# A change to a kernel

A Trainium2 kernel in raw Bass for eight cores. Each change is traced through the code before it is run; then its result is given, and at the end why.

## The inputs

From the reference program:

~~~python
kernel_name = 'mk_seq_postln_d1_jaxref_1024_1cb6d5'
def setup_inputs(seed: int = 0):
    np.random.seed(seed)
    _w = jnp.asarray
    def _L0_attn_setup():
        import jax, jax.numpy as jnp
        import numpy as np
        NUM_HEADS = 16
        key = jax.random.key(seed)
        kx, kq, kk, kv = jax.random.split(key, 4)
        N, S, D = (2, 4096, 1024)
        scale = 1.0 / np.sqrt(D)
        x = jax.random.normal(kx, (N, S, D), dtype=jnp.float32)
        Wq = jax.random.normal(kq, (D, D), dtype=jnp.float32) * scale
        Wk = jax.random.normal(kk, (D, D), dtype=jnp.float32) * scale
        Wv = jax.random.normal(kv, (D, D), dtype=jnp.float32) * scale
        return {'x': x, 'Wq': Wq, 'Wk': Wk, 'Wv': Wv}
    _L0_attn_in = _L0_attn_setup()
    def _L0_ffn_setup():
        import jax, jax.numpy as jnp
        import numpy as np
        HIDDEN = 1024
        NUM_EXPERTS = 16
        TOP_K = 6
        EPS = 1e-10
        key = jax.random.key(seed)
        k1, k2, k3, k4 = jax.random.split(key, 4)
        tokens = jax.random.normal(k1, (4, 2048, HIDDEN), dtype=jnp.float32)
        bound = 1.0 / np.sqrt(HIDDEN)
        router_w = jax.random.uniform(k2, (NUM_EXPERTS, HIDDEN), jnp.float32, -bound, bound)
        router_b = jax.random.uniform(k3, (NUM_EXPERTS,), jnp.float32, -bound, bound)
        expert_w = jax.random.normal(k4, (NUM_EXPERTS, HIDDEN, HIDDEN), dtype=jnp.float32) / np.sqrt(HIDDEN)
        return {'tokens': tokens, 'router_w': router_w, 'router_b': router_b, 'expert_w': expert_w}
    _L0_ffn_in = _L0_ffn_setup()
    _d = {
        "L0_attn_x": _L0_attn_in["x"],
        "L0_attn_Wq": _L0_attn_in["Wq"],
        "L0_attn_Wk": _L0_attn_in["Wk"],
        "L0_attn_Wv": _L0_attn_in["Wv"],
        "L0_ffn_router_w": _L0_ffn_in["router_w"],
        "L0_ffn_router_b": _L0_ffn_in["router_b"],
        "L0_ffn_expert_w": _L0_ffn_in["expert_w"],
    }
    _x0 = _d["L0_attn_x"]
    _d["L0_attn_x"] = jax.random.normal(jax.random.fold_in(jax.random.key(seed), 1), (4, 4096, 1024), dtype=_x0.dtype)
    del _x0
    return _d
~~~

## The kernel

This version passes the check below.

~~~python
import numpy as np
import ml_dtypes
import concourse.bass as bass
import concourse.mybir as mybir
from concourse.bass_utils import run_bass_kernel_spmd
dt = mybir.dt
AF = mybir.ActivationFunctionType
ALU = mybir.AluOpType
AX = mybir.AxisListType
BF16 = ml_dtypes.bfloat16
D = 1024
SQ = 4096
TOK = 2048
NE = 16
CH = 8
NPAIR = 8
NSEC = SQ // 512
NKC = SQ // 128
NQB = TOK // 256
NT = TOK // 128
WPB = NKC // 2
NWIN = NPAIR * NQB * WPB
EPS_LN = 1e-5
EPS_MOE = 1e-10
VW = 66
RING = 6
MM512 = 216.0
class Line:
    def __init__(self, sem):
        self.sem = sem
        self.n = 0
        self.fns = []
        self.passed = {}
    def do(self, fn):
        self.fns.append(fn)
    def tick(self, fn):
        self.n += 1
        self.fns.append(lambda e: fn(e).then_inc(self.sem, 1))
        return (self.sem, self.n)
    def wait(self, token):
        if token is None:
            return
        sem, v = token
        if self.passed.get(id(sem), 0) >= v:
            return
        self.passed[id(sem)] = v
        self.fns.append(lambda e: e.wait_ge(sem, v))
def build():
    nc = bass.Bass("TRN2", target_bir_lowering=False)
    d_xs = nc.dram_tensor("xs", [NSEC, 128, 4096], dt.float32, kind="ExternalInput").ap()
    d_xtm = nc.dram_tensor("xtm", [TOK, D], dt.float32, kind="ExternalInput").ap()
    d_wp = nc.dram_tensor("wp", [NPAIR, 128, 3072], dt.float32, kind="ExternalInput").ap()
    d_rw = nc.dram_tensor("rw", [128, CH * NE], dt.float32, kind="ExternalInput").ap()
    d_rb = nc.dram_tensor("rb", [128, 2 * NE], dt.float32, kind="ExternalInput").ap()
    d_ew = nc.dram_tensor("ew", [NE, 128, CH * D], dt.float32, kind="ExternalInput").ap()
    d_idb = nc.dram_tensor("idb", [128, 128], dt.bfloat16, kind="ExternalInput").ap()
    d_y = nc.dram_tensor("y", [TOK, D], dt.float32, kind="ExternalOutput").ap()
    cms = []
    def alloc(name, shape, dtype, psum=False):
        cm = nc.psum_tensor(name, shape, dtype) if psum else nc.sbuf_tensor(name, shape, dtype)
        cms.append(cm)
        return cm.__enter__()
    def mksem(name):
        cm = nc.semaphore(name)
        cms.append(cm)
        return cm.__enter__()
    idb = alloc("s_idb", [128, 128], dt.bfloat16)
    rwb = alloc("s_rwb", [128, CH * NE], dt.bfloat16)
    rb2 = alloc("s_rb2", [128, 2 * NE], dt.float32)
    XT = alloc("s_XT", [128, NSEC * 4096], dt.bfloat16)
    ACC = alloc("s_ACC", [128, NT * D], dt.float32)
    KV = alloc("s_KV", [128, 2 * (SQ + NKC * 2 * VW + TOK)], dt.bfloat16)
    WP = alloc("s_WP", [128, 2 * 3072], dt.bfloat16)
    PR = alloc("s_PR", [128, RING * 1024], dt.bfloat16)
    X1B = alloc("s_X1B", [128, 2 * D], dt.bfloat16)
    OB = alloc("s_OB", [128, 2 * 264], dt.float32)
    TMP = alloc("s_TMP", [128, 256], dt.float32)
    RZ = alloc("s_RZ", [128, 4], dt.float32)
    GT = alloc("s_GT", [128, NT * NE], dt.float32)
    EP2 = alloc("s_EP2", [128, NT], dt.float32)
    ST = alloc("s_ST", [128, 12], dt.float32)
    MV = alloc("s_MV", [128, NT * 2], dt.float32)
    LV = alloc("s_LV", [128, NT], dt.float32)
    RS = alloc("s_RS", [128, NT], dt.float32)
    LG = alloc("s_LG", [128, 32], dt.float32)
    EX = alloc("s_EX", [128, 32], dt.float32)
    SL = alloc("s_SL", [128, 32], dt.float32)
    M8 = alloc("s_M8", [128, 16], dt.float32)
    SM = alloc("s_SM", [128, 20], dt.float32)
    PS = alloc("s_PS", [128, 4096], dt.float32, psum=True)
    def bank(i, w=512):
        return PS[:, i * 512: i * 512 + w]
    def kt_buf(c):
        return KV[:, (c % 2) * SQ: (c % 2 + 1) * SQ]
    VOFF = 2 * SQ
    VSZ = NKC * 2 * VW
    def v_buf(c):
        return KV[:, VOFF + (c % 2) * VSZ: VOFF + (c % 2 + 1) * VSZ]
    QOFF = VOFF + 2 * VSZ
    def q_buf(c):
        return KV[:, QOFF + (c % 2) * TOK: QOFF + (c % 2 + 1) * TOK]
    def w_buf(c, m):
        o = (c % 2) * 3072 + m * 1024
        return WP[:, o: o + 1024]
    def xsec(s):
        return XT[:, s * 4096: (s + 1) * 4096]
    def acc(t, lo=0, hi=D):
        return ACC[:, t * D + lo: t * D + hi]
    X1T = XT[:, 0:NT * D]
    EWB = [XT[:, 16384:24576], XT[:, 24576:32768], KV[:, 0:8192], KV[:, 8192:16384]]
    gC = mksem("gC")
    gX = [mksem(f"gX{s}") for s in range(NSEC)]
    gW = [mksem("gW0"), mksem("gW1")]
    gE = [mksem(f"gE{i}") for i in range(4)]
    yA = [mksem(f"yA{i}") for i in range(NQB)]
    yO = mksem("yO")
    T = Line(mksem("tS"))
    V = Line(mksem("vS"))
    S = Line(mksem("sS"))
    G = Line(mksem("pS"))
    Y = Line(mksem("yS"))
    def load(line, dst, src, sem):
        line.do(lambda e: e.dma_start(out=dst, in_=src).then_inc(sem, 16))
    def vdrain():
        V.do(lambda v: v.drain())
    w_tok = {}
    x_tok = {}
    def load_w(c, gate=None):
        G.wait(gate)
        load(G, WP[:, (c % 2) * 3072: (c % 2 + 1) * 3072], d_wp[c], gW[c % 2])
        w_tok[c] = (gW[c % 2], 16 * (c // 2 + 1))
    load_w(0)
    for s in range(NSEC):
        load(G, xsec(s), d_xs[s], gX[s])
        x_tok[s] = (gX[s], 16)
    load_w(1)
    load(G, rwb[:, :], d_rw, gC)
    load(G, idb[:, :], d_idb, gC)
    load(G, rb2[:, :], d_rb, gC)
    const_tok = (gC, 48)
    x0_tok = {}
    Y.wait(x_tok[NSEC - 2])
    for t in range(NT):
        load(Y, acc(t), d_xtm[t * 128:(t + 1) * 128, :], yA[t // 2])
        x0_tok[t // 2] = (yA[t // 2], 32)
    V.do(lambda v: v.memset(KV[:, VOFF:VOFF + 2 * VSZ], 1.0))
    vdrain()
    free = {b: [] for b in range(8)}
    fill_banks = [[4, 5, 7]]
    fu = [0]
    k_tok, q_tok, v_tok = {}, {}, {}
    unfinished = [False]
    def claim(b):
        for tok in free[b]:
            T.wait(tok)
    def fill_bank():
        b = fill_banks[0][fu[0] % len(fill_banks[0])]
        fu[0] += 1
        claim(b)
        return b
    def unit_kq(c, s, m):
        b = fill_bank()
        T.wait(w_tok[c])
        T.wait(x_tok[s])
        for dc in range(CH):
            def mm(t, dc=dc):
                return t.matmul(bank(b), w_buf(c, m)[:, dc * 128:(dc + 1) * 128],
                                xsec(s)[:, dc * 512:(dc + 1) * 512],
                                start=(dc == 0), stop=(dc == CH - 1))
            unfinished[0] = dc < CH - 1
            if dc < CH - 1:
                T.do(mm)
            else:
                done = T.tick(mm)
            if dc < CH - 1:
                yield MM512
        V.wait(done)
        dst = (kt_buf(c) if m == 0 else q_buf(c))[:, s * 512:(s + 1) * 512]
        tok = V.tick(lambda v: v.tensor_copy(dst, bank(b)))
        free[b] = [tok]
        (k_tok if m == 0 else q_tok)[(c, s)] = tok
        yield MM512
    def unit_v(c, s):
        b = fill_bank()
        T.wait(w_tok[c])
        T.wait(x_tok[s])
        for tt in range(4):
            for dc in range(CH):
                def mm(t, dc=dc, tt=tt):
                    return t.matmul(
                        PS[:, b * 512 + tt * 128: b * 512 + (tt + 1) * 128],
                        xsec(s)[:, dc * 512 + tt * 128: dc * 512 + (tt + 1) * 128],
                        w_buf(c, 2)[:, dc * 128:(dc + 1) * 128],
                        start=(dc == 0), stop=(dc == CH - 1))
                if (tt, dc) != (3, CH - 1):
                    T.do(mm)
                else:
                    done = T.tick(mm)
                unfinished[0] = (tt, dc) != (3, CH - 1)
                if dc % 4 == 3 and unfinished[0]:
                    yield MM512
        V.wait(done)
        dst = v_buf(c).rearrange("p (k h w) -> p k h w", h=2, w=VW)[:, s * 4:(s + 1) * 4, :, 0:64]
        src = bank(b).rearrange("p (k h w) -> p k h w", h=2, w=64)
        tok = V.tick(lambda v: v.tensor_copy(dst, src))
        free[b] = [tok]
        v_tok[(c, s)] = tok
        yield MM512
    def run(unit):
        for _ in unit:
            pass
    act = {}
    pending = []
    credit = [0.0]
    def fill(ns):
        credit[0] = min(credit[0] + ns, 5 * MM512)
        while pending and credit[0] >= MM512 / 2:
            cost = next(pending[0], None)
            if cost is None:
                pending.pop(0)
                continue
            credit[0] -= cost
            if not unfinished[0]:
                break
    def settle():
        while unfinished[0]:
            next(pending[0])
    def need(table, key):
        while key not in table:
            if next(pending[0], None) is None:
                pending.pop(0)
        return table[key]
    def split(n):
        c, r = divmod(n, NQB * WPB)
        qb, w = divmod(r, WPB)
        return c, qb, 2 * w
    def slot_of(n):
        return n % 2 if n < WPB else n % 3
    def scores(n):
        c, qb, kc = split(n)
        i = slot_of(n)
        claim(2 * i)
        claim(2 * i + 1)
        T.wait(need(k_tok, (c, kc // 4)))
        T.wait(need(q_tok, (c, qb // 2)))
        for k in range(2):
            for h in range(2):
                def mm(t, h=h, k=k):
                    rows = slice(h * 64, (h + 1) * 64)
                    o = (2 * i + h) * 512 + k * 256
                    return t.matmul(PS[:, o:o + 256],
                                    kt_buf(c)[rows, (kc + k) * 128:(kc + k + 1) * 128],
                                    q_buf(c)[rows, qb * 256:(qb + 1) * 256],
                                    start=True, stop=True, tile_position=(h * 64, 0))
                if (k, h) == (1, 1):
                    done = T.tick(mm)
                else:
                    T.do(mm)
        S.wait(done)
        act[n] = S.tick(lambda s: s.activation(
            PR[:, (n % RING) * 1024:(n % RING + 1) * 1024],
            PS[:, i * 1024:(i + 1) * 1024], AF.Exp, bias=-3.0, scale=0.125))
        free[2 * i] = free[2 * i + 1] = [act[n]]
    def values(n):
        c, qb, kc = split(n)
        T.wait(act[n])
        T.wait(need(v_tok, (c, kc // 4)))
        if kc == 0:
            claim(6)
        for k in range(2):
            for h in range(2):
                for q in range(2):
                    def mm(t, h=h, q=q, k=k):
                        o = 6 * 512 + (h * 2 + q) * VW
                        p = (n % RING) * 1024 + h * 512 + k * 256 + q * 128
                        v0 = ((kc + k) * 2 + h) * VW
                        return t.matmul(PS[:, o:o + 65], PR[:, p:p + 128],
                                        v_buf(c)[:, v0:v0 + 65],
                                        start=(kc + k == 0 and h == 0 and q == 0),
                                        stop=(kc + k == NKC - 1), skip_group_check=True)
                    if kc + k == NKC - 1 and h == 1 and q == 1:
                        epilogue(c, qb, T.tick(mm))
                    else:
                        T.do(mm)
    epi_tok = {}
    def epilogue(c, qb, done):
        ob = OB[:, (qb % 2) * 264:(qb % 2 + 1) * 264]
        V.wait(done)
        tok = V.tick(lambda v: v.tensor_copy(
            ob.rearrange("p (g w) -> p g w", w=VW)[:, :, 0:65],
            bank(6, 264).rearrange("p (g w) -> p g w", w=VW)[:, :, 0:65]))
        free[6] = [tok]
        epi_tok[(c, qb)] = tok
        V.wait(x0_tok[qb])
        o = ob.rearrange("p (h q w) -> p h q w", h=2, w=VW)
        rz = RZ[:, :].rearrange("p (h q) -> p h q", h=2)
        tmp = TMP[:, :].rearrange("p (h q w) -> p h q w", h=2, w=64)
        a = ACC[:, qb * 2 * D:(qb + 1) * 2 * D].rearrange("p (q w) -> p q w", q=2)
        vdrain()
        V.do(lambda v: v.reciprocal(rz, o[:, :, :, 64]))
        vdrain()
        for h in range(2):
            V.do(lambda v, h=h: v.tensor_tensor(
                tmp[:, h], o[:, h, :, 0:64],
                rz[:, h].unsqueeze(2).to_broadcast([128, 2, 64]), ALU.mult))
        vdrain()
        for h in range(2):
            lo = (2 * c + h) * 64
            V.do(lambda v, h=h, lo=lo: v.tensor_tensor(
                a[:, :, lo:lo + 64], tmp[:, h], a[:, :, lo:lo + 64], ALU.add))
    x1_tok, x1t_tok, gate_tok, mv_tok, rs_tok = {}, {}, {}, {}, {}
    def mv(t, k):
        return MV[:, t * 2 + k: t * 2 + k + 1]
    def stats(t):
        vdrain()
        for k in range(2):
            V.do(lambda v, k=k: v.bn_stats(ST[:, k * 6:(k + 1) * 6], acc(t, k * 512, (k + 1) * 512)))
        vdrain()
        mv_tok[t] = V.tick(lambda v: v.bn_aggr(MV[:, t * 2: t * 2 + 2], ST[:, :]))
    def rstd(t, n):
        S.wait(mv_tok[t + n - 1])
        var = MV[:, t * 2:(t + n) * 2].rearrange("p (i k) -> p i k", k=2)[:, :, 1]
        S.do(lambda s: s.activation(LV[:, t:t + n], var, AF.Ln, bias=eps_ap[:, :], scale=1.0))
        S.do(lambda s: s.drain())
        tok = S.tick(lambda s: s.activation(RS[:, t:t + n], LV[:, t:t + n], AF.Exp,
                                            bias=0.0, scale=-0.5))
        for i in range(n):
            rs_tok[t + i] = tok
    eps_ap = alloc("s_eps", [128, 1], dt.float32)
    V.do(lambda v: v.memset(eps_ap[:, :], EPS_LN))
    def x1b(t):
        return X1B[:, (t % 2) * D:(t % 2 + 1) * D]
    def normal1(t):
        V.wait(rs_tok[t])
        V.wait(x1t_tok.get(t - 2))
        V.do(lambda v: v.tensor_scalar(x1b(t), acc(t), mv(t, 0), RS[:, t:t + 1],
                                       ALU.subtract, ALU.mult))
        x1_tok[t] = V.tick(lambda v: v.tensor_scalar(acc(t), acc(t), mv(t, 0), RS[:, t:t + 1],
                                                     ALU.subtract, ALU.mult))
    def turn1(t, half):
        T.wait(x1_tok[t])
        T.wait(const_tok)
        b = fill_bank()
        for cc in range(4):
            def mm(t_, cc=cc):
                d0 = (half * 4 + cc) * 128
                return t_.matmul(PS[:, b * 512 + cc * 128: b * 512 + (cc + 1) * 128],
                                 x1b(t)[:, d0:d0 + 128], idb[:, :], start=True, stop=True)
            if cc < 3:
                T.do(mm)
            else:
                done = T.tick(mm)
        V.wait(done)
        dst = X1T[:, t * D + half * 512: t * D + (half + 1) * 512]
        x1t_tok[t] = V.tick(lambda v: v.tensor_copy(dst, bank(b)))
        free[b] = [x1t_tok[t]]
    lg_tok = {}
    def logits(qb):
        b = fill_bank()
        T.wait(x1t_tok[qb * 2 + 1])
        for i in range(2):
            t = qb * 2 + i
            for dc in range(CH):
                def mm(t_, t=t, i=i, dc=dc):
                    return t_.matmul(PS[:, b * 512 + i * NE: b * 512 + (i + 1) * NE],
                                     X1T[:, t * D + dc * 128: t * D + (dc + 1) * 128],
                                     rwb[:, dc * NE:(dc + 1) * NE],
                                     start=(dc == 0), stop=(dc == CH - 1))
                if (i, dc) != (1, CH - 1):
                    T.do(mm)
                else:
                    done = T.tick(mm)
        V.wait(done)
        V.wait(const_tok)
        free[b] = [V.tick(lambda v: v.tensor_tensor(LG[:, :], bank(b, 2 * NE), rb2[:, :], ALU.add))]
        l3 = LG[:, :].rearrange("p (i e) -> p i e", i=2)
        vdrain()
        V.do(lambda v: v.reduce_max(SM[:, 0:2], l3, axis=AX.X))
        vdrain()
        lg_tok[qb] = V.tick(lambda v: v.tensor_tensor(
            l3, l3, SM[:, 0:2].unsqueeze(2).to_broadcast([128, 2, NE]), ALU.subtract))
    ex_tok = {}
    def router_exp(qb):
        S.wait(lg_tok[qb])
        ex_tok[qb] = S.tick(lambda s: s.activation(EX[:, :], LG[:, :], AF.Exp, bias=0.0, scale=1.0))
    def gating(qb):
        V.wait(ex_tok[qb])
        e3 = EX[:, :].rearrange("p (i e) -> p i e", i=2)
        s3 = SL[:, :].rearrange("p (i e) -> p i e", i=2)
        m3 = M8[:, :].rearrange("p (i k) -> p i k", i=2)
        def sm(k):
            return SM[:, k * 2:(k + 1) * 2]
        def wide(ap):
            return ap.unsqueeze(2).to_broadcast([128, 2, NE])
        V.do(lambda v: v.reduce_sum(sm(1), e3, axis=AX.X))
        for i in range(2):
            V.do(lambda v, i=i: v.max(M8[:, i * 8:(i + 1) * 8], EX[:, i * NE:(i + 1) * NE]))
        vdrain()
        V.do(lambda v: v.reciprocal(sm(2), sm(1)))
        V.do(lambda v: v.reduce_sum(sm(3), m3[:, :, 0:6], axis=AX.X))
        V.do(lambda v: v.tensor_tensor(s3, e3, m3[:, :, 5:6].to_broadcast([128, 2, NE]), ALU.is_ge))
        vdrain()
        V.do(lambda v: v.tensor_tensor(sm(4), sm(3), sm(2), ALU.mult))
        vdrain()
        V.do(lambda v: v.tensor_scalar(sm(5), sm(4), EPS_MOE, None, ALU.add))
        vdrain()
        V.do(lambda v: v.reciprocal(sm(6), sm(5)))
        vdrain()
        V.do(lambda v: v.tensor_tensor(sm(7), sm(4), sm(6), ALU.mult))
        V.do(lambda v: v.tensor_tensor(sm(8), sm(2), sm(6), ALU.mult))
        vdrain()
        V.do(lambda v: v.tensor_scalar(EP2[:, qb * 2:(qb + 1) * 2], sm(7), EPS_MOE, None, ALU.mult))
        V.do(lambda v: v.tensor_scalar(sm(9), sm(7), EPS_MOE, None, ALU.max))
        vdrain()
        V.do(lambda v: v.reciprocal(sm(1), sm(9)))
        vdrain()
        V.do(lambda v: v.tensor_tensor(sm(3), sm(8), sm(1), ALU.mult))
        vdrain()
        V.do(lambda v: v.tensor_tensor(e3, e3, wide(sm(3)), ALU.mult))
        vdrain()
        g3 = GT[:, qb * 32:(qb + 1) * 32].rearrange("p (i e) -> p i e", i=2)
        gate_tok[qb] = V.tick(lambda v: v.tensor_tensor(g3, s3, e3, ALU.mult))
        vdrain()
    e_tok = {}
    mm_end = {}
    eps_tok = {}
    early = set()
    def load_e(e, gate=None):
        G.wait(gate)
        load(G, EWB[e % 4], d_ew[e], gE[e % 4])
        e_tok[e] = (gE[e % 4], 16 * (e // 4 + 1))
    def gcol(e, t):
        return GT[:, t * NE + e: t * NE + e + 1]
    def expert_early(e, t):
        T.wait(e_tok[e])
        T.wait(x1t_tok[t])
        early.add((e, t))
        for jh in range(2):
            b = fill_bank()
            for dc in range(CH):
                def mm(t_, dc=dc, jh=jh, b=b):
                    return t_.matmul(bank(b), X1T[:, t * D + dc * 128: t * D + (dc + 1) * 128],
                                     EWB[e % 4][:, dc * D + jh * 512: dc * D + (jh + 1) * 512],
                                     start=(dc == 0), stop=(dc == CH - 1))
                unfinished[0] = dc < CH - 1
                if dc < CH - 1:
                    T.do(mm)
                else:
                    done = T.tick(mm)
                if dc < CH - 1:
                    yield MM512
            V.wait(done)
            a = acc(t, jh * 512, (jh + 1) * 512)
            free[b] = [V.tick(lambda v, a=a, b=b: v.scalar_tensor_tensor(
                a, bank(b), gcol(e, t), a, ALU.mult, ALU.add))]
            if jh == 1:
                eps_due.append((t, free[b][0]))
            yield MM512
    eps_due = []
    def add_eps(t, after):
        S.wait(after)
        eps_tok[t] = S.tick(lambda s: s.activation(acc(t), acc(t), AF.Identity,
                                                   bias=EP2[:, t:t + 1], scale=1.0))
    slots = [0]
    nslots = [3]
    def expert(e, t):
        i = slots[0] % nslots[0]
        slots[0] += 1
        o = i * 1024
        claim(2 * i)
        claim(2 * i + 1)
        T.wait(e_tok[e])
        T.wait(x1t_tok[t])
        for jh in range(2):
            for dc in range(CH):
                def mm(t_, dc=dc, jh=jh):
                    return t_.matmul(PS[:, o + jh * 512: o + (jh + 1) * 512],
                                     X1T[:, t * D + dc * 128: t * D + (dc + 1) * 128],
                                     EWB[e % 4][:, dc * D + jh * 512: dc * D + (jh + 1) * 512],
                                     start=(dc == 0), stop=(dc == CH - 1))
                if (jh, dc) != (1, CH - 1):
                    T.do(mm)
                else:
                    done = T.tick(mm)
        mm_end[e] = done
        V.wait(done)
        V.wait(gate_tok[t // 2])
        V.wait(eps_tok.get(t))
        tok = V.tick(lambda v: v.scalar_tensor_tensor(
            acc(t), PS[:, o:o + 1024], gcol(e, t), acc(t), ALU.mult, ALU.add))
        free[2 * i] = free[2 * i + 1] = [tok]
        if e == 0:
            add_eps(t, tok)
    def normal2(t):
        V.wait(rs_tok[t])
        o_tok = V.tick(lambda v: v.tensor_scalar(acc(t), acc(t), mv(t, 0), RS[:, t:t + 1],
                                                 ALU.subtract, ALU.mult))
        Y.wait(o_tok)
        load(Y, d_y[t * 128:(t + 1) * 128, :], acc(t), yO)
    later = {}
    def at(g, fn):
        later.setdefault(g, []).append(fn)
    def proj_units(c):
        return [u for s in range(NSEC) for u in
                ([unit_kq(c, s, 0), unit_v(c, s)] + ([unit_kq(c, s, 1)] if s < NQB // 2 else []))]
    per_pair = NQB * WPB
    last0 = (NPAIR - 1) * per_pair
    for qb in range(NQB - 1):
        base = (last0 + (qb + 1) * WPB) // 2 + 2
        for i in range(2):
            t = qb * 2 + i
            at(base + i, lambda t=t: stats(t))
            at(base + 3 + i, lambda t=t: normal1(t))
            at(base + 5 + i, lambda t=t: turn1(t, 0))
            at(base + 6 + i, lambda t=t: turn1(t, 1))
        at(base + 2, lambda qb=qb: rstd(qb * 2, 2))
        at(base + 8, lambda qb=qb: logits(qb))
        at(base + 9, lambda qb=qb: router_exp(qb))
        at(base + 10, lambda qb=qb: gating(qb))
        at(base + 11, lambda qb=qb: pending.extend(
            expert_early(0, t) for t in (qb * 2, qb * 2 + 1)))
    pending.extend(proj_units(0))
    todo = []
    for m in range(NWIN // 2):
        n = 2 * m
        c = n // per_pair
        r = n % per_pair
        if n == WPB:
            settle()
            fill_banks[0] = [7]
        if r == WPB * 2 and c == 0:
            while pending:
                run(pending.pop(0))
            pending.extend(proj_units(1))
        if r == 8 and 0 < c < NPAIR - 1:
            pending.extend(proj_units(c + 1))
        for k in range(2):
            scores(n + k)
            todo.append(n + k)
        ended = False
        while todo and todo[0] <= n - 2 and not (ended and todo[0] % WPB == 0):
            ended = todo[0] % WPB == WPB - 1
            values(todo.pop(0))
        fill(720.0 if c == 0 else 620.0)
        for fn in later.pop(m, []):
            settle()
            fn()
        if r == per_pair - 2 and c < NPAIR - 1:
            for unit in list(pending):
                run(unit)
            pending.clear()
            if c + 2 < NPAIR:
                load_w(c + 2, (T.sem, T.n))
            else:
                load_e(0, (T.sem, T.n))
                load_e(1)
    while todo:
        values(todo.pop(0))
    att_end = (T.sem, T.n)
    load_e(2, att_end)
    load_e(3)
    settle()
    rest = list(pending)
    pending.clear()
    for unit in rest:
        run(unit)
    for m in sorted(later):
        for fn in later.pop(m):
            fn()
    for unit in pending:
        run(unit)
    pending.clear()
    for t, tok in eps_due:
        add_eps(t, tok)
    head = [(e, t) for e in range(2) for t in range(14) if (e, t) not in early]
    def ahead():
        if head:
            expert(*head[0])
            early.add(head.pop(0))
    stats(14)
    stats(15)
    rstd(14, 2)
    ahead()
    normal1(14)
    normal1(15)
    ahead()
    for t in (14, 15):
        turn1(t, 0)
        ahead()
        turn1(t, 1)
    ahead()
    logits(7)
    router_exp(7)
    ahead()
    gating(7)
    ahead()
    nslots[0] = 4
    for e in range(NE):
        for t in range(NT):
            if (e, t) in early:
                continue
            expert(e, t)
            if e == NE - 1:
                stats(t)
                rstd(t, 1)
                if t > 0:
                    normal2(t - 1)
        if e == 1:
            load_e(4, mm_end[0])
        if e + 3 < NE and e >= 2:
            load_e(e + 3, mm_end[e - 1])
    normal2(NT - 1)
    Y.wait((yO, 16 * NT))
    G.wait((yO, 16 * NT))
    with nc.Block() as block:
        @block.sync
        def _(e):
            for fn in Y.fns:
                fn(e)
        @block.gpsimd
        def _(e):
            for fn in G.fns:
                fn(e)
        @block.tensor
        def _(e):
            for fn in T.fns:
                fn(e)
        @block.vector
        def _(e):
            for fn in V.fns:
                fn(e)
        @block.scalar
        def _(e):
            for fn in S.fns:
                fn(e)
    for cm in cms[::-1]:
        cm.__exit__(None, None, None)
    return nc
_NC = None
def kernel(L0_attn_x, L0_attn_Wq, L0_attn_Wk, L0_attn_Wv,
           L0_ffn_router_w, L0_ffn_router_b, L0_ffn_expert_w):
    global _NC
    x = np.ascontiguousarray(np.asarray(L0_attn_x, dtype=np.float32))
    def by_pair(w):
        wt = np.asarray(w, np.float32).T.reshape(CH, 128, NPAIR, 128)
        return wt.transpose(2, 1, 0, 3)
    wp = np.ascontiguousarray(np.stack(
        [by_pair(L0_attn_Wk), by_pair(L0_attn_Wq), by_pair(L0_attn_Wv)], axis=2
    ).reshape(NPAIR, 128, 3072))
    rw = np.ascontiguousarray(np.asarray(L0_ffn_router_w, np.float32).T.reshape(
        CH, 128, NE).transpose(1, 0, 2).reshape(128, CH * NE))
    rb = np.ascontiguousarray(np.broadcast_to(
        np.tile(np.asarray(L0_ffn_router_b, np.float32), 2), (128, 2 * NE)))
    ew = np.ascontiguousarray(np.asarray(L0_ffn_expert_w, np.float32).reshape(
        NE, CH, 128, D).transpose(0, 2, 1, 3).reshape(NE, 128, CH * D))
    idb = np.eye(128, dtype=BF16)
    in_maps = []
    for core in range(8):
        n, h = core // 2, core % 2
        own = x[n, h * TOK:(h + 1) * TOK]
        other = x[n, (1 - h) * TOK:(2 - h) * TOK]
        xa = np.concatenate([own, other], axis=0).reshape(NSEC, 512, CH, 128)
        in_maps.append({
            "xs": np.ascontiguousarray(xa.transpose(0, 3, 2, 1).reshape(NSEC, 128, 4096)),
            "xtm": np.ascontiguousarray(own),
            "wp": wp, "rw": rw, "rb": rb, "ew": ew, "idb": idb,
        })
    if _NC is None:
        _NC = build()
    res = run_bass_kernel_spmd(_NC, in_maps, core_ids=list(range(8)))
    out = np.concatenate([r["y"] for r in res.results], axis=0)
    return out.reshape(4, SQ, D)
~~~

## The check

Each version is built for the chip and then run in the instruction-level simulator with its race detector on. The run must end, and the outputs must be finite and agree with the reference within bounds. A version can fail by a data race, a semaphore race, a deadlock, NaN or inf, wrong values, a read of memory that it has not written, or a refusal by the build. The simulator fills memory that was never written with NaN and refuses most reads of bytes that still belong to an earlier tile. The race detector takes semaphore waits and drains, with what follows from them, as order. Queue order serves between TensorE's matmuls and transposes, except in the row-tile case below; on another engine it does not order a compute instruction's write after an earlier compute instruction's read, whatever the distance. It also counts as data races, when nothing orders them, two engines on one PSUM bank and 32-partition quadrant, reads included; two matmuls from different row tiles of one tiling mode into one bank and quadrant; and two Pool instructions in which different Q7 cores both read or both write the same 16 partitions, the cores being counted from each operand's start partition. A wait on an engine's compute instruction covers its earlier compute instructions. Most reads of SBUF or PSUM bytes last written under another tensor's name are refused, padding included.

## Change 1, to the kernel above

~~~diff
--- before.py
+++ after.py
@@ -19,12 +19,12 @@
 NQB = TOK // 256
 NT = TOK // 128
 WPB = NKC // 2
+LEAD = 3
 NWIN = NPAIR * NQB * WPB
 EPS_LN = 1e-5
 EPS_MOE = 1e-10
 VW = 66
 RING = 6
-MM512 = 216.0
 class Line:
     def __init__(self, sem):
         self.sem = sem
@@ -109,6 +109,7 @@
     X1T = XT[:, 0:NT * D]
     EWB = [XT[:, 16384:24576], XT[:, 24576:32768], KV[:, 0:8192], KV[:, 8192:16384]]
     gC = mksem("gC")
+    gK = mksem("gK")
     gX = [mksem(f"gX{s}") for s in range(NSEC)]
     gW = [mksem("gW0"), mksem("gW1")]
     gE = [mksem(f"gE{i}") for i in range(4)]
@@ -128,11 +129,16 @@
     def load_w(c, gate=None):
         G.wait(gate)
         load(G, WP[:, (c % 2) * 3072: (c % 2 + 1) * 3072], d_wp[c], gW[c % 2])
-        w_tok[c] = (gW[c % 2], 16 * (c // 2 + 1))
-    load_w(0)
+        for m in range(3):
+            w_tok[(c, m)] = (gW[c % 2], 16 * (c // 2 + 1))
+    load(G, WP[:, 0:1024], d_wp[0][:, 0:1024], gK)
+    w_tok[(0, 0)] = (gK, 16)
     for s in range(NSEC):
         load(G, xsec(s), d_xs[s], gX[s])
         x_tok[s] = (gX[s], 16)
+        if s == 0:
+            load(G, WP[:, 1024:3072], d_wp[0][:, 1024:3072], gW[0])
+            w_tok[(0, 1)] = w_tok[(0, 2)] = (gW[0], 16)
     load_w(1)
     load(G, rwb[:, :], d_rw, gC)
     load(G, idb[:, :], d_idb, gC)
@@ -146,7 +152,7 @@
     V.do(lambda v: v.memset(KV[:, VOFF:VOFF + 2 * VSZ], 1.0))
     vdrain()
     free = {b: [] for b in range(8)}
-    fill_banks = [[4, 5, 7]]
+    fill_banks = [[7, 2, 3]]
     fu = [0]
     k_tok, q_tok, v_tok = {}, {}, {}
     unfinished = [False]
@@ -160,7 +166,7 @@
         return b
     def unit_kq(c, s, m):
         b = fill_bank()
-        T.wait(w_tok[c])
+        T.wait(w_tok[(c, m)])
         T.wait(x_tok[s])
         for dc in range(CH):
             def mm(t, dc=dc):
@@ -173,16 +179,16 @@
             else:
                 done = T.tick(mm)
             if dc < CH - 1:
-                yield MM512
+                yield 1
         V.wait(done)
         dst = (kt_buf(c) if m == 0 else q_buf(c))[:, s * 512:(s + 1) * 512]
         tok = V.tick(lambda v: v.tensor_copy(dst, bank(b)))
         free[b] = [tok]
         (k_tok if m == 0 else q_tok)[(c, s)] = tok
-        yield MM512
+        yield 1
     def unit_v(c, s):
         b = fill_bank()
-        T.wait(w_tok[c])
+        T.wait(w_tok[(c, 2)])
         T.wait(x_tok[s])
         for tt in range(4):
             for dc in range(CH):
@@ -198,30 +204,30 @@
                     done = T.tick(mm)
                 unfinished[0] = (tt, dc) != (3, CH - 1)
                 if dc % 4 == 3 and unfinished[0]:
-                    yield MM512
+                    yield 1
         V.wait(done)
         dst = v_buf(c).rearrange("p (k h w) -> p k h w", h=2, w=VW)[:, s * 4:(s + 1) * 4, :, 0:64]
         src = bank(b).rearrange("p (k h w) -> p k h w", h=2, w=64)
         tok = V.tick(lambda v: v.tensor_copy(dst, src))
         free[b] = [tok]
         v_tok[(c, s)] = tok
-        yield MM512
+        yield 1
     def run(unit):
         for _ in unit:
             pass
     act = {}
     pending = []
-    credit = [0.0]
-    def fill(ns):
-        credit[0] = min(credit[0] + ns, 5 * MM512)
-        while pending and credit[0] >= MM512 / 2:
-            cost = next(pending[0], None)
-            if cost is None:
+    def fill(steps):
+        while pending and steps > 0:
+            if next(pending[0], None) is None:
                 pending.pop(0)
                 continue
-            credit[0] -= cost
+            steps -= 1
             if not unfinished[0]:
                 break
+    def next_up(units):
+        i = 1 if unfinished[0] else 0
+        pending[i:i] = units
     def settle():
         while unfinished[0]:
             next(pending[0])
@@ -230,14 +236,16 @@
             if next(pending[0], None) is None:
                 pending.pop(0)
         return table[key]
-    def split(n):
-        c, r = divmod(n, NQB * WPB)
-        qb, w = divmod(r, WPB)
-        return c, qb, 2 * w
+    order = [(0, qb, 4 * s + 2 * k) for s in range(NSEC) for qb in range(LEAD) for k in range(2)]
+    order += [(c, qb, 2 * w) for c in range(NPAIR) for qb in range(NQB) for w in range(WPB)
+              if c > 0 or qb >= LEAD]
+    NLEAD = LEAD * WPB
     def slot_of(n):
-        return n % 2 if n < WPB else n % 3
+        return n % 2 if n < NLEAD + 2 else (n - NLEAD - 2) % 3
+    def acc_bank(c, qb):
+        return (6, 4, 5)[qb] if c == 0 and qb < LEAD else 6
     def scores(n):
-        c, qb, kc = split(n)
+        c, qb, kc = order[n]
         i = slot_of(n)
         claim(2 * i)
         claim(2 * i + 1)
@@ -262,16 +270,17 @@
             PS[:, i * 1024:(i + 1) * 1024], AF.Exp, bias=-3.0, scale=0.125))
         free[2 * i] = free[2 * i + 1] = [act[n]]
     def values(n):
-        c, qb, kc = split(n)
+        c, qb, kc = order[n]
         T.wait(act[n])
         T.wait(need(v_tok, (c, kc // 4)))
+        ab = acc_bank(c, qb)
         if kc == 0:
-            claim(6)
+            claim(ab)
         for k in range(2):
             for h in range(2):
                 for q in range(2):
                     def mm(t, h=h, q=q, k=k):
-                        o = 6 * 512 + (h * 2 + q) * VW
+                        o = ab * 512 + (h * 2 + q) * VW
                         p = (n % RING) * 1024 + h * 512 + k * 256 + q * 128
                         v0 = ((kc + k) * 2 + h) * VW
                         return t.matmul(PS[:, o:o + 65], PR[:, p:p + 128],
@@ -286,10 +295,11 @@
     def epilogue(c, qb, done):
         ob = OB[:, (qb % 2) * 264:(qb % 2 + 1) * 264]
         V.wait(done)
+        ab = acc_bank(c, qb)
         tok = V.tick(lambda v: v.tensor_copy(
             ob.rearrange("p (g w) -> p g w", w=VW)[:, :, 0:65],
-            bank(6, 264).rearrange("p (g w) -> p g w", w=VW)[:, :, 0:65]))
-        free[6] = [tok]
+            bank(ab, 264).rearrange("p (g w) -> p g w", w=VW)[:, :, 0:65]))
+        free[ab] = [tok]
         epi_tok[(c, qb)] = tok
         V.wait(x0_tok[qb])
         o = ob.rearrange("p (h q w) -> p h q w", h=2, w=VW)
@@ -350,11 +360,17 @@
                 T.do(mm)
             else:
                 done = T.tick(mm)
+        unfinished[0] = False
         V.wait(done)
         dst = X1T[:, t * D + half * 512: t * D + (half + 1) * 512]
         x1t_tok[t] = V.tick(lambda v: v.tensor_copy(dst, bank(b)))
         free[b] = [x1t_tok[t]]
+        yield 1
     lg_tok = {}
+    later = {}
+    step = [0]
+    def at(m, fn):
+        later.setdefault(m, []).append(fn)
     def logits(qb):
         b = fill_bank()
         T.wait(x1t_tok[qb * 2 + 1])
@@ -379,6 +395,12 @@
         vdrain()
         lg_tok[qb] = V.tick(lambda v: v.tensor_tensor(
             l3, l3, SM[:, 0:2].unsqueeze(2).to_broadcast([128, 2, NE]), ALU.subtract))
+        if qb < NQB - 1:
+            at(step[0] + 3, lambda: router_exp(qb))
+            at(step[0] + 4, lambda: gating(qb))
+            at(step[0] + 6, lambda: pending.extend(
+                expert_early(0, t) for t in (qb * 2, qb * 2 + 1)))
+        yield 1
     ex_tok = {}
     def router_exp(qb):
         S.wait(lg_tok[qb])
@@ -448,14 +470,14 @@
                 else:
                     done = T.tick(mm)
                 if dc < CH - 1:
-                    yield MM512
+                    yield 1
             V.wait(done)
             a = acc(t, jh * 512, (jh + 1) * 512)
             free[b] = [V.tick(lambda v, a=a, b=b: v.scalar_tensor_tensor(
                 a, bank(b), gcol(e, t), a, ALU.mult, ALU.add))]
             if jh == 1:
                 eps_due.append((t, free[b][0]))
-            yield MM512
+            yield 1
     eps_due = []
     def add_eps(t, after):
         S.wait(after)
@@ -497,9 +519,6 @@
                                                  ALU.subtract, ALU.mult))
         Y.wait(o_tok)
         load(Y, d_y[t * 128:(t + 1) * 128, :], acc(t), yO)
-    later = {}
-    def at(g, fn):
-        later.setdefault(g, []).append(fn)
     def proj_units(c):
         return [u for s in range(NSEC) for u in
                 ([unit_kq(c, s, 0), unit_v(c, s)] + ([unit_kq(c, s, 1)] if s < NQB // 2 else []))]
@@ -510,27 +529,24 @@
         for i in range(2):
             t = qb * 2 + i
             at(base + i, lambda t=t: stats(t))
-            at(base + 3 + i, lambda t=t: normal1(t))
-            at(base + 5 + i, lambda t=t: turn1(t, 0))
-            at(base + 6 + i, lambda t=t: turn1(t, 1))
-        at(base + 2, lambda qb=qb: rstd(qb * 2, 2))
-        at(base + 8, lambda qb=qb: logits(qb))
-        at(base + 9, lambda qb=qb: router_exp(qb))
-        at(base + 10, lambda qb=qb: gating(qb))
-        at(base + 11, lambda qb=qb: pending.extend(
-            expert_early(0, t) for t in (qb * 2, qb * 2 + 1)))
-    pending.extend(proj_units(0))
+            at(base + 4 + i, lambda t=t: normal1(t))
+        at(base + 3, lambda qb=qb: rstd(qb * 2, 2))
+        at(base + 7, lambda qb=qb: next_up(
+            [turn1(qb * 2 + i, half) for i in range(2) for half in range(2)] + [logits(qb)]))
+    pending.extend([unit_kq(0, 0, 0), unit_kq(0, 0, 1), unit_v(0, 0), unit_kq(0, 1, 0),
+                    unit_v(0, 1), unit_kq(0, 1, 1)])
+    pending.extend(u for s in range(2, NSEC) for u in (unit_kq(0, s, 0), unit_v(0, s)))
+    pending.extend(unit_kq(0, s, 1) for s in range(2, NQB // 2))
+    for _ in range(3):
+        run(pending.pop(0))
+    fill_banks[0] = [7]
     todo = []
     for m in range(NWIN // 2):
+        step[0] = m
         n = 2 * m
         c = n // per_pair
         r = n % per_pair
-        if n == WPB:
-            settle()
-            fill_banks[0] = [7]
-        if r == WPB * 2 and c == 0:
-            while pending:
-                run(pending.pop(0))
+        if n == NLEAD + WPB:
             pending.extend(proj_units(1))
         if r == 8 and 0 < c < NPAIR - 1:
             pending.extend(proj_units(c + 1))
@@ -538,12 +554,14 @@
             scores(n + k)
             todo.append(n + k)
         ended = False
-        while todo and todo[0] <= n - 2 and not (ended and todo[0] % WPB == 0):
-            ended = todo[0] % WPB == WPB - 1
+        while todo and todo[0] <= n - 2:
+            c_, qb_, kc_ = order[todo[0]]
+            if ended and kc_ == 0:
+                break
+            ended = kc_ == NKC - 2
             values(todo.pop(0))
-        fill(720.0 if c == 0 else 620.0)
+        fill(8 if n < NLEAD else 4 if c == 0 else 3)
         for fn in later.pop(m, []):
-            settle()
             fn()
         if r == per_pair - 2 and c < NPAIR - 1:
             for unit in list(pending):
@@ -564,12 +582,12 @@
     pending.clear()
     for unit in rest:
         run(unit)
-    for m in sorted(later):
-        for fn in later.pop(m):
+    while later:
+        for fn in later.pop(min(later)):
             fn()
-    for unit in pending:
-        run(unit)
-    pending.clear()
+        for unit in list(pending):
+            run(unit)
+        pending.clear()
     for t, tok in eps_due:
         add_eps(t, tok)
     head = [(e, t) for e in range(2) for t in range(14) if (e, t) not in early]
@@ -585,11 +603,11 @@
     normal1(15)
     ahead()
     for t in (14, 15):
-        turn1(t, 0)
+        run(turn1(t, 0))
         ahead()
-        turn1(t, 1)
+        run(turn1(t, 1))
     ahead()
-    logits(7)
+    run(logits(7))
     router_exp(7)
     ahead()
     gating(7)
~~~

### Trace

1. The diff in order.
 - `LEAD = 3` is added and `MM512` is removed.
 - Semaphore `gK` is added. Pair 0 weights load in two pieces, `WP[:, 0:1024]` on `gK` and `WP[:, 1024:3072]` on `gW[0]`. `w_tok` is keyed by (c, m).
 - `fill_banks` starts `[[7, 2, 3]]`. Units yield 1 and `fill` counts steps. `next_up` is added.
 - `order` replaces `split`. `slot_of` and `acc_bank` change use of banks 0-6, and `values` and `epilogue` use `ab`.
 - `turn1` and `logits` become generators. `logits` schedules `router_exp` at step+3, `gating` at step+4 and the early experts at step+6.
 - The `later` times change. The `settle()` before late functions, the switch at n == WPB and the pair 0 flush go.
 - The tail loop becomes `while later`, running `pending` after each key.

2. Weights. Can the split token be met by the wrong load? K units wait (gK, 16), and Q and V units wait (gW[0], 16). `load_w(2)` takes gW[0] to 32 and is gated by `(T.sem, T.n)` at r == 126, after pair 0 and pair 1 units were emitted and T waited for 16. WP columns 0:1024 have their last pair 0 reader before that gate. The DMA increments of one semaphore do not overlap, so this closes.

3. Start of the loop. Three units take banks 7, 2, 3, then only 7. `scores(0)` claims 0 and 1; `scores(1)` claims 2 and 3, whose `free` entries hold the Q and V copies. Window 4 is (0, 2, 0) and needs q_tok (0, 1); `need` drives `pending` until `unit_kq(0, 1, 1)` is through. No K, Q or V slice is read before its copy token.

4. Do the lead accumulators meet slot 2? Windows 42/43, 44/45, 46/47 finish qb 0, 1, 2 in banks 6, 4, 5. At n=48 values 45 and 46 are emitted. At n=50 value 47 is emitted, then `ended and kc_ == 0` breaks before 48. Slot 2 first occurs at (52-50)%3 = 2, and `scores(52)` claims 4 and 5 with both epilogue tokens in `free`. Value 48 claims 6. The first matmul of each bank alone has start, and the Trainium skill (PSUM) gives a clear of that one bank's bits only, so open sums in 4, 5, 6 survive each other.

5. PR ring. `scores(53)` writes slot 5, last read by value 47, emitted at n=50. S waits for the score matmul, behind value 47 on T. OB, TMP and RZ reuse across the three epilogues has `vdrain()` between each read and rewrite. Closed.

6. Buffer turnover. `proj_units(1)` enters at n=64 and writes the second halves. `proj_units(2)` enters at n=136; value 127, the last reader of pair 0's V, is emitted at n=130. The copies wait for later matmuls. Closed.

7. Can `normal1(t+2)` come before `turn1(t)` on X1B, since turns now ride in `pending`? For qb 0 base is (896+16)//2+2 = 458. `next_up` runs at 465, turns are emitted at 466, 467, 468, 469, logits(0) at 470. `normal1(2)` is at 470 after the fill, `normal1(3)` at 471; `x1t_tok[0]` and `x1t_tok[1]` exist. For qb 2, an early expert gives 3, 3, 2 steps at 479, 480, 481 and stops with `unfinished` False, so `next_up` at 481 inserts at index 0. The period is 8 steps and repeats at 489, 497, 505. Turns for qb 5 are emitted at 506-509 and logits(5) at 510. `normal1(12)` at 510 finds `x1t_tok[10]`. Closed.

8. LG and EX, middle trip. logits(1) is at 478, router_exp(1) at 481, gating(1) at 482, logits(2) at 486. `gating` has `V.wait(ex_tok[qb])`, so V's next write of LG follows S's read. `router_exp(2)` waits `lg_tok[2]`, behind gating(1) on V with its drains, so the rewrite of EX follows its reads. The single buffers depend on gating(qb) preceding logits(qb+1).

9. LG and EX, last trip. The loop ends at m=511. logits(5) at 510 put router_exp(5) at 513 and gating(5) at 514. For qb 6, base is 506 and `next_up` of its turns and logits is at 513, registered at setup. In the tail, key 513 runs `next_up`, then `router_exp(5)`, and then `for unit in list(pending): run(unit)` emits four turns and logits(6). Only then does key 514 run.

10. LG at that point. S has `activation(EX, LG)` for qb 5. V then has `tensor_tensor(LG[:, :], bank(b, 2 * NE), rb2...)` of logits(6), with waits on T's tick and on gC. Does one of these carry S's read? `ex_tok[5]` is waited only in gating(5), emitted later. T's last wait on S is `act[1023]`, ahead of router_exp(5) on S. `normal1(12)` and `normal1(13)` wait for rstd(12), issued at 509. Nothing orders V's write after S's read of LG.

11. EX too. logits(6) has `step[0]` = 511, so router_exp(6) joins key 514 behind gating(5). S waits `lg_tok[6]`, a V tick emitted before gating(5), and then overwrites EX while gating(5) does `reduce_sum`, `max` and an in-place multiply on it. Nothing orders these either.

12. Remaining places. The final `run(logits(7))`, `router_exp(7)`, `gating(7)` come after gating(6) at key 515. The early experts' `next` calls do not split an accumulation with a turn in bank 7. The one extra semaphore is no burden, and no SBUF is added.

13. Weighing. Lead banks, weight tokens and X1B close. The tail emits logits(6) before gating(5) whatever the hardware timing, leaving LG and EX each with unordered accesses by VectorE and ScalarE. Every wait there has a producer ahead of it, so a hang is not expected. Wrong gates are possible, but the race detector should speak first. The forecast is a data race in the tail, on LG first and then EX.

Verdict before the run: it fails with a data race (chance of passing: 4 in 100).

### Result

The version failed with a data race.

~~~text
RaceCondition: Single-core race (core 0)
WRITE(s_LG) without proper synchronization with prior op READ(s_LG) which is Activation instruction #1044, but this WRITE is only synchronized with Activation instructions through #1043.
Prior Instruction I-25381 : ACT Activation out=[dt.float32@s_EX_set:[[32, 128], [1, 32]]] in=[dt.float32@s_LG_set:[[32, 128], [1, 32]], 0, 1, 0] func=ActivationFunctionType.Exp  update:S[sS]++1
Current Instruction I-22553 : DVE TensorTensor out=[dt.float32@s_LG_set:[[32, 128], [1, 32]]] in=[dt.float32@s_PS_set+3584:[[4096, 128], [1, 32]], dt.float32@s_rb2_set:[[32, 128], [1, 32]]] op=AluOpType.add  update:S[vS]++1
~~~

## Trying a fix

Steps 9 to 11 found this. Activation #1044 is `router_exp(5)`, reading `s_LG`; the DVE write from `s_PS_set+3584`, bank 7, is the `rb2` add of `logits(6)`, ordered only through #1043. A repair must emit `gating(5)` before the tail runs `logits(6)`, which also protects `EX`.

~~~diff
--- before.py
+++ after.py
@@ -584,6 +584,7 @@
         run(unit)
     while later:
-        for fn in later.pop(min(later)):
-            fn()
+        while later:
+            for fn in later.pop(min(later)):
+                fn()
         for unit in list(pending):
             run(unit)
~~~

The first tail pass emits `router_exp(5)` and `gating(5)` before any unit, so VectorE waits for the read of `LG` before `logits(6)`, and ScalarE's rewrite of `EX` follows `gating(5)` through `lg_tok[6]`. That unit's new keys get a second pass, then experts for tiles 12 and 13 run. No key's function in these passes adds another key, so the loops end. The remaining risk is a later fault hidden by this stop. Chance of passing: 90 in 100.

The patched version passed the check.

The pass confirms the order: no race is reported with `gating(5)` emitted before `logits(6)`; the patched version was not run on a chip. The patch cures the fault and keeps the deferred units, only running ready keys ahead of them in the tail. "A repair must emit" is too strong: second `LG` and `EX` buffers could also separate the accesses. The main loop still relies on its step offsets and has no guard.

## Why change 1 failed

The deciding rule is the Trainium skill's, in its big-picture page: engines run in parallel and only semaphores order them. Before the change `logits`, `router_exp` and `gating` ran as direct calls at ascending keys, and the tail ran all remaining keys before the units that they had added, so each gating's `V.wait(ex_tok[qb])` preceded the next write of `LG`.

On a chip. The LG read would probably finish early on a chip. The EX overwrite starts once lg_tok[6] is met, while gating(5) is reading EX, so wrong gates are likely there (not run).

The trace in hindsight. The forecast before the first run was right. Steps 9 and 10 decided it: the tail order at key 513, then the absence of any wait carrying router_exp(5)'s read. The result confirms the LG pair, and its #1043 fits step 10's `act[1023]`, four activations after those of rstd(12), as the last ScalarE work that VectorE's waits cover. Step 11's EX race is a second fault that the message does not report; the patched version lacks it, because lg_tok[6] now follows gating(5) and its drains on VectorE. Its pass also supports the closures of the lead banks, weight tokens and X1B under the checker.

To carry over. When stages move into deferred queues, replay the tail drain as well as the steady loop, and check for each single buffer that the consumer carrying the cross-engine wait is still emitted before the next producer on the same engine, or that the next producer itself waits for the buffer's last read.
